# A change to a kernel

A Trainium2 kernel in Tile for eight cores. Each change is traced through the code before it is run; then its result is given, and at the end why.

## The inputs

From the reference program:

~~~python
kernel_name = 'mk_decoder_preln_d1_seqx_r4_88b04d'
~~~

The reference program's inputs, by name, type and shape, before any split over the cores:

~~~text
x: bfloat16 [4, 512, 256]
ctx_1024: bfloat16 [4, 1601, 256]
L0_attn_wq: bfloat16 [256, 256]
L0_attn_bq: bfloat16 [256]
L0_attn_wk: bfloat16 [256, 256]
L0_attn_bk: bfloat16 [256]
L0_attn_wv: bfloat16 [256, 256]
L0_attn_bv: bfloat16 [256]
L0_attn_wo: bfloat16 [256, 256]
L0_attn_bo: bfloat16 [256]
L0_attn_gamma: bfloat16 [256]
L0_attn_beta: bfloat16 [256]
L0_xattn_Wq: bfloat16 [256, 256]
L0_xattn_Wk: bfloat16 [256, 256]
L0_xattn_Wv: bfloat16 [256, 256]
L0_xattn_Wo: bfloat16 [256, 256]
L0_ffn_gate_w: bfloat16 [8, 256]
L0_ffn_w1: bfloat16 [8, 256, 256]
L0_ffn_b1: bfloat16 [8, 256]
L0_ffn_w2: bfloat16 [8, 256, 256]
L0_ffn_b2: bfloat16 [8, 256]
L0_ffn_w3: bfloat16 [8, 256, 256]
L0_ffn_b3: bfloat16 [8, 256]
L0_ffn_sw1: bfloat16 [512, 256]
L0_ffn_sw2: bfloat16 [512, 256]
L0_ffn_sw3: bfloat16 [256, 512]
~~~

## The kernel

This version passes the check below.

~~~python
import numpy as np
import ml_dtypes
import concourse.bass as bass
from concourse import mybir
AF = mybir.ActivationFunctionType
ALU = mybir.AluOpType
AX = mybir.AxisListType
BF = mybir.dt.bfloat16
F32 = mybir.dt.float32
I32 = mybir.dt.int32
ET = mybir.EngineType
WARM = 8
FORCE = False
NK = 1601
NKT = 13
def input_shard_spec():
    return {
        "x": (("core_a", "core_b"), "hbm", None),
        "ctx_1024": (("core_a", "core_b"), None, None),
    }
def kernel(tc, ins, outs):
    nc = tc.nc
    mm = nc.tensor.matmul
    def const(name, arr):
        return nc.inline_tensor(np.ascontiguousarray(arr).astype(ml_dtypes.bfloat16), name=name)
    cst = np.zeros((128, 272))
    cst[:, 0:128] = np.eye(128)
    for jj in range(4):
        cst[jj, 128 + 32 * jj : 160 + 32 * jj] = 1.0
    for p in range(128):
        cst[p, 256 + p // 16] = 1.0
    c_cst = const("c_cst", cst)
    sel_np = np.zeros((16, 16, 128))
    for r in range(16):
        sel_np[r, r, :] = 1.0
    c_sel = const("c_sel", sel_np)
    from contextlib import ExitStack
    with ExitStack() as es:
        es.enter_context(tc.manual_schedule(engines={ET.PE, ET.Activation, ET.DVE, ET.Pool}))
        cp = es.enter_context(tc.sbuf_pool(name="cp", bufs=1))
        wk = es.enter_context(tc.sbuf_pool(name="wk", bufs=2))
        pp = es.enter_context(tc.sbuf_pool(name="pp", bufs=6))
        psS = es.enter_context(tc.psum_pool(name="psS", bufs=2))
        psA = es.enter_context(tc.psum_pool(name="psA", bufs=2))
        psM = es.enter_context(tc.psum_pool(name="psM", bufs=2))
        def T(shape, dt, name):
            return cp.tile(shape, dt, name=name)
        x_sb = T([128, 2, 256], BF, "x_sb")
        nc.sync.dma_start(out=x_sb[:], in_=ins["x"][0].rearrange("(n p) d -> p n d", p=128))
        cst_t = T([128, 272], BF, "cst")
        nc.scalar.dma_start(out=cst_t[:], in_=c_cst[:, :])
        ident = cst_t[:, 0:128]
        S4 = cst_t[0:4, 128:256]
        parm = cst_t[:, 256:264]
        wq = T([128, 2, 256], BF, "wq")
        wkk = T([128, 2, 256], BF, "wkk")
        wv = T([128, 2, 256], BF, "wv")
        bqx = T([1, 256], BF, "bqx")
        bkx = T([1, 256], BF, "bkx")
        bvr = T([4, 64], BF, "bvr")
        sel = T([128, 16, 128], BF, "sel")
        wo = T([64, 4, 256], BF, "wo")
        ones1 = T([1, 128], BF, "ones1")
        nc.gpsimd.memset(ones1[:], 1.0)
        pad = {}
        for nm in ("k0", "q0", "k1", "q1"):
            pad[nm] = T([128, 4, 4, 32], BF, "pad" + nm)
            nc.gpsimd.memset(pad[nm][:, :, :, 16:32], 0.0)
        nc.sync.dma_start(out=wkk[:], in_=ins["L0_attn_wk"][:, :].rearrange("(k p) e -> p k e", p=128))
        nc.scalar.dma_start(out=wq[:], in_=ins["L0_attn_wq"][:, :].rearrange("(k p) e -> p k e", p=128))
        for t, nm in ((bkx, "L0_attn_bk"), (bqx, "L0_attn_bq")):
            nc.gpsimd.dma_start(out=t[:], in_=ins[nm][:].rearrange("(o d) -> o d", o=1))
        nc.scalar.dma_start(out=wv[:], in_=ins["L0_attn_wv"][:, :].rearrange("(k p) e -> p k e", p=128))
        nc.gpsimd.memset(sel[:], 0.0)
        nc.gpsimd.dma_start(out=sel[0:16, :, :], in_=c_sel[:, :, :])
        nc.gpsimd.dma_start(out=bvr[:], in_=ins["L0_attn_bv"][:].rearrange("(j r) -> j r", j=4))
        def tload(name, src, rows, cols):
            t = T([128, cols // 128, rows], BF, name)
            nc.sync.dma_start_transpose(out=t[:], in_=src)
            return t
        WT = {}
        ctxT = T([128, 2, 1616], BF, "ctxT")
        cT1 = T([128, 2, 16], BF, "cT1")
        WT["Wk"] = tload("xWk", ins["L0_xattn_Wk"][:, :], 256, 256)
        nc.sync.dma_start_transpose(out=ctxT[:, :, 0:1600], in_=ins["ctx_1024"][0, 0:1600, :])
        nc.sync.dma_start_transpose(out=cT1[:], in_=ins["ctx_1024"][0, 1585:1601, :])
        WT["Wv"] = tload("xWv", ins["L0_xattn_Wv"][:, :], 256, 256)
        nc.scalar.dma_start(out=wo[:], in_=ins["L0_attn_wo"][:, :].rearrange("(jj r) e -> r jj e", jj=4))
        bo = T([128, 256], BF, "bo")
        gam = T([128, 256], BF, "gam")
        bet = T([128, 256], BF, "bet")
        for t, nm in ((bo, "L0_attn_bo"), (gam, "L0_attn_gamma"), (bet, "L0_attn_beta")):
            nc.scalar.dma_start(out=t[:], in_=ins[nm][:].partition_broadcast(128))
        WT["Wq"] = tload("xWq", ins["L0_xattn_Wq"][:, :], 256, 256)
        WT["Wo"] = tload("xWo", ins["L0_xattn_Wo"][:, :], 256, 256)
        gw = T([8, 256], BF, "gw")
        b1 = T([128, 8, 256], BF, "b1")
        b2 = T([128, 256], BF, "b2")
        b2x = T([128, 256], BF, "b2x")
        nc.gpsimd.memset(b2[:], 0.0)
        b3 = T([128, 8, 256], BF, "b3")
        nc.sync.dma_start(out=gw[:], in_=ins["L0_ffn_gate_w"][:, :])
        nc.sync.dma_start(out=b1[:], in_=ins["L0_ffn_b1"][:, :].partition_broadcast(128))
        nc.sync.dma_start(out=b2[0:8, :], in_=ins["L0_ffn_b2"][:, :])
        nc.sync.dma_start(out=b3[:], in_=ins["L0_ffn_b3"][:, :].partition_broadcast(128))
        sw1T = tload("sw1T", ins["L0_ffn_sw1"][:, :], 512, 256)
        sw2T = tload("sw2T", ins["L0_ffn_sw2"][:, :], 512, 256)
        sw3T = tload("sw3T", ins["L0_ffn_sw3"][:, :], 256, 512)
        w1T = tload("w1T", ins["L0_ffn_w1"][:, :, :].rearrange("e h d -> (e h) d"), 2048, 256)
        w3T = tload("w3T", ins["L0_ffn_w3"][:, :, :].rearrange("e h d -> (e h) d"), 2048, 256)
        w2T = tload("w2T", ins["L0_ffn_w2"][:, :, :].rearrange("e d h -> (e d) h"), 2048, 256)
        mhalf = T([128, 2], F32, "mhalf")
        nc.gpsimd.memset(mhalf[:], -0.5)
        nc.scalar.preload_act_table(AF.Exp)
        warm = T([128, 512], BF, "warm")
        nc.vector.memset(warm[:], 0.0)
        def busy(n, pool=None, tag="m"):
            pw = (pool or psM).tile([128, 512], F32, name=f"pw{n}", tag=tag)
            for _ in range(n):
                mm(pw[:], lhsT=warm[:, 0:128], rhs=warm[:], start=True, stop=True)
        busy(10)
        def fl2(ap):
            return ap.rearrange("p j t -> p (j t)")
        def fl3(ap):
            return ap.rearrange("p a j t -> p (a j t)")
        def ln_scale(stats_srcs, tag):
            n = len(stats_srcs)
            st = wk.tile([128, n, 6], F32, name="st" + tag, tag=f"st{n}")
            mv = wk.tile([128, n, 2], F32, name="mv" + tag, tag=f"mv{n}")
            for i, s in enumerate(stats_srcs):
                nc.vector.bn_stats(st[:, i, :], s)
            for i in range(n):
                nc.vector.bn_aggr(mv[:, i, :], st[:, i, :])
            ve = wk.tile([128, n], F32, name="ve" + tag, tag=f"ve{n}")
            nc.vector.tensor_scalar(ve[:], mv[:, :, 1], 1e-5, None, ALU.add)
            rs = wk.tile([128, n], F32, name="rs" + tag, tag=f"rs{n}")
            nc.gpsimd.tensor_tensor(rs[:], ve[:], mhalf[:, 0:n], ALU.pow)
            return mv, rs
        def layernorm(dst, src, tag):
            mv, rs = ln_scale([src], tag)
            nc.vector.tensor_scalar(dst, src, mv[:, 0, 0:1], rs[:, 0:1], ALU.subtract, ALU.mult)
        def transpose2(src_bf, name, tag="tr"):
            pt = psM.tile([128, 2, 128], BF, name="pt" + name, tag="m")
            for k in range(2):
                nc.tensor.transpose(pt[:, k, :], src_bf[:, k * 128 : (k + 1) * 128], ident)
            o = wk.tile([128, 2, 128], BF, name="tr" + name, tag=tag)
            nc.vector.tensor_copy(o[:], pt[:])
            return o
        z1 = T([128, 2, 256], BF, "z1")
        zT = T([128, 2, 2, 128], BF, "zT")
        mv, rs = ln_scale([x_sb[:, 0, :], x_sb[:, 1, :]], "a")
        for t in range(2):
            nc.vector.tensor_scalar(z1[:, t, :], x_sb[:, t, :], mv[:, t, 0:1], rs[:, t : t + 1], ALU.subtract, ALU.mult)
            pt = psM.tile([128, 2, 128], BF, name=f"pz{t}", tag="m")
            for k in range(2):
                nc.tensor.transpose(pt[:, k, :], z1[:, t, k * 128 : (k + 1) * 128], ident)
            (nc.vector.tensor_copy if t == 0 else nc.scalar.copy)(zT[:, :, t, :], pt[:])
        Qs = T([128, 2, 4, 4, 32], BF, "Qs")
        Ks = T([128, 2, 4, 4, 32], BF, "Ks")
        Qb = T([128, 2, 4, 512], BF, "Qb")
        nc.vector.memset(Qb[:, 0, :, :], 0.0)
        nc.gpsimd.memset(Qb[:, 1, :, :], 0.0)
        prj = {}
        for t in range(2):
            for w, bx, nm in ((wkk, bkx, "k"), (wq, bqx, "q")):
                pq = psS.tile([128, 4, 4, 16], F32, name=f"pq{nm}{t}", tag="s") if t == 0 else psM.tile([128, 4, 4, 16], F32, name=f"pq{nm}{t}", tag="m")
                pqf = pq[:].rearrange("p j a d -> p (j a d)")
                for k in range(2):
                    mm(pqf, lhsT=zT[:, k, t, :], rhs=w[:, k, :], start=(k == 0), stop=False)
                mm(pqf, lhsT=ones1[:], rhs=bx[:], start=False, stop=True)
                prj[nm + str(t)] = pq
            if t == 0:
                busy(4, psA, "acc")
        for t in range(2):
            nc.vector.tensor_copy(pad[f"k{t}"][:, :, :, 0:16], prj[f"k{t}"][:].rearrange("p j a d -> p a j d"))
            nc.scalar.copy(pad[f"q{t}"][:, :, :, 0:16], prj[f"q{t}"][:].rearrange("p j a d -> p a j d"))
            nc.vector.transpose(Ks[:, t, :, :, :].rearrange("p a j t -> p (a j t)"), pad[f"k{t}"][:].rearrange("p a j t -> p (a j t)"))
            nc.vector.transpose(Qs[:, t, :, :, :].rearrange("p a j t -> p (a j t)"), pad[f"q{t}"][:].rearrange("p a j t -> p (a j t)"))
            for b in range(4):
                nc.vector.tensor_copy(Qb[32 * b : 32 * b + 32, t, b, :], fl3(Qs[32 * b : 32 * b + 32, t, :, :, :]))
        busy(6, psA, "acc")
        Vs = T([128, 8, 4, 17], BF, "Vs")
        nc.gpsimd.memset(Vs[:, :, :, 16:17], 1.0)
        Vx = T([128, NKT, 16, 17], BF, "Vx")
        nc.gpsimd.memset(Vx[:, :, :, 16:17], 1.0)
        KT = T([128, 2, NK], BF, "KT")
        def emit_vself():
            pv = psM.tile([128, 8, 4, 16], F32, name="pv", tag="m")
            first = True
            for b in range(8):
                t, g = b // 4, b % 4
                for k in range(2):
                    for jj in range(4):
                        mm(
                            pv[32 * jj : 32 * jj + 32, b, :, :].rearrange("p a d -> p (a d)"),
                            lhsT=zT[:, k, t, 32 * g : 32 * g + 32],
                            rhs=wv[:, k, 64 * jj : 64 * jj + 64],
                            start=(b == 0 and k == 0), stop=False, skip_group_check=True,
                        )
            mm(pv[:].rearrange("p b a d -> p b (a d)"), lhsT=S4, rhs=bvr[:].unsqueeze(1).to_broadcast([4, 8, 64]),
               start=False, stop=True, skip_group_check=True)
            nc.vector.tensor_copy(Vs[:, :, :, 0:16], pv[:])
        def kv_units():
            def kunit(c):
                n0, n1 = c * 512, min(NK, c * 512 + 512)
                if c == 3:
                    nc.gpsimd.tensor_copy(ctxT[:, :, 1600:1601], cT1[:, :, 15:16])
                for hb in range(2):
                    pk = psM.tile([128, 512], F32, name=f"pk{c}{hb}", tag="m")
                    for k in range(2):
                        mm(pk[:, 0 : n1 - n0], lhsT=WT["Wk"][:, k, hb * 128 : hb * 128 + 128],
                           rhs=ctxT[:, k, n0:n1], start=(k == 0), stop=(k == 1))
                        if k == 0:
                            yield (n1 - n0) * 0.52
                    nc.vector.tensor_copy(KT[:, hb, n0:n1], pk[:, 0 : n1 - n0])
                    yield (n1 - n0) * 0.52
            def vunit(kt):
                n0, n1 = kt * 128, min(NK, kt * 128 + 128)
                pv2 = psM.tile([128, 256], F32, name=f"pvx{kt}", tag="m")
                for k in range(2):
                    mm(pv2[0 : n1 - n0, :], lhsT=ctxT[:, k, n0:n1], rhs=WT["Wv"][:, k, :],
                       start=(k == 0), stop=(k == 1))
                nc.vector.tensor_copy(
                    Vx[0 : n1 - n0, kt, :, 0:16],
                    pv2[0 : n1 - n0, :].rearrange("p (h d) -> p h d", d=16))
            for c in range(4):
                yield from kunit(c)
                for kt in range(4 * c, min(NKT, 4 * c + 4)):
                    vunit(kt)
                    yield 270
        cur = [None]
        def idle(n):
            while n > 0 and cur[0] is not None:
                a = cur[0].acc[:]
                a = a.rearrange("p b a d -> p (b a d)") if len(a.shape) == 4 else a.rearrange("p h d -> p (h d)")
                mm(a, lhsT=warm[:, 0:128], rhs=warm[:, 0:272], start=False, stop=False, skip_group_check=True)
                n -= 272
        good = T([128, 4], F32, "good")
        x1 = [T([128, 256], F32, f"x1_{t}") for t in range(2)]
        x2 = [T([128, 256], F32, f"x2_{t}") for t in range(2)]
        o_sb = T([128, 2, 256], BF, "o_sb")
        def softmax_out(acc, n, nm, gcol, shifted):
            den = wk.tile([128, n], F32, name="den" + nm, tag="den")
            nc.vector.tensor_copy(den[:], acc[:, :, 16])
            rec = wk.tile([128, n], F32, name="rec" + nm, tag="rec")
            nc.vector.reciprocal(rec[:], den[:])
            cx = wk.tile([128, 256], BF, name="cx" + nm, tag="cx")
            nc.vector.tensor_tensor(cx[:].rearrange("p (n d) -> p n d", d=16), acc[:, :, 0:16], rec[:].unsqueeze(2).to_broadcast([128, n, 16]), ALU.mult)
            def count():
                lo = wk.tile([128, n], F32, name="lo" + nm, tag="lo")
                nc.vector.tensor_scalar(lo[:], den[:], 1e-30, None, ALU.is_ge)
                hi = wk.tile([128, n], F32, name="hi" + nm, tag="hi")
                nc.vector.scalar_tensor_tensor(hi[:], den[:], 1e30, lo[:], ALU.is_le, ALU.mult)
                nc.vector.tensor_reduce(good[:, gcol : gcol + 1], hi[:], AX.X, ALU.add)
            return cx, (None if shifted else count)
        def neg_max_rows(mx, nm):
            nm_bf = wk.tile([128, 16], BF, name="nmx" + nm, tag="nmx")
            nc.vector.tensor_scalar(nm_bf[:], mx, -1.0, None, ALU.mult)
            pt = psM.tile([16, 128], BF, name="pnm" + nm, tag="m")
            nc.tensor.transpose(pt[:], nm_bf[:], ident)
            r = wk.tile([16, 128], BF, name="nmr" + nm, tag="nmr")
            nc.vector.tensor_copy(r[:], pt[:])
            return r
        class Self:
            def __init__(self, t, nm, shifted=False):
                self.t, self.nm, self.nmr, self.shifted = t, nm, None, shifted
            def maxes(self):
                t, nm = self.t, self.nm
                mx = wk.tile([128, 16], F32, name="mx" + nm, tag="mx")
                for b in range(4):
                    for ap in range(4):
                        pm = psM.tile([128, 512], F32, name=f"pm{nm}{b}{ap}", tag="m")
                        mm(pm[:], lhsT=fl2(Qs[32 * b : 32 * b + 16, t, ap, :, :]), rhs=fl3(Ks[32 * b : 32 * b + 16, t, :, :, :]), start=True, stop=True)
                        nc.vector.reduce_max(mx[:, 4 * b + ap : 4 * b + ap + 1], pm[:], AX.X)
                self.nmr = neg_max_rows(mx[:], nm)
            def steps(self):
                t, nm = self.t, self.nm
                self.acc = psA.tile([128, 4, 4, 17], F32, name="acc" + nm, tag="acc")
                out = []
                for a in range(4):
                    pair = {}
                    for bp in range(2):
                        out.append(self.step(a, bp, pair))
                return out
            def step(self, a, bp, pair):
                t, nm = self.t, self.nm
                def score():
                    ps = psS.tile([128, 2, 512], F32, name=f"ps{nm}{a}{bp}", tag="s")
                    for bb in range(2):
                        b = 2 * bp + bb
                        mm(ps[:, bb, :], lhsT=fl2(Ks[:, t, a, :, :]), rhs=Qb[:, t, b, :],
                           start=True, stop=not self.shifted, skip_group_check=True)
                        if self.shifted:
                            for ap in range(4):
                                mm(ps[:, bb, 128 * ap : 128 * ap + 128], lhsT=sel[0:16, 4 * b + ap, :], rhs=self.nmr[:],
                                   start=False, stop=(ap == 3), skip_group_check=True)
                    P = pp.tile([128, 2, 512], BF, name=f"P{nm}{a}{bp}", tag="P")
                    nc.scalar.activation(P[:], ps[:], AF.Exp, scale=0.25)
                    pair[bp] = P
                def av():
                    P = pair[bp]
                    for bb in range(2):
                        b = 2 * bp + bb
                        for ap in range(4):
                            mm(self.acc[:, b, ap, :], lhsT=P[:, bb, 128 * ap : 128 * ap + 128], rhs=Vs[:, 4 * t + b, a, :],
                               start=(a == 0 and b == 0 and ap == 0), stop=(a == 3), skip_group_check=True)
                return score, av
            def post(self):
                t, nm = self.t, self.nm
                zb = wk.tile([128, 256], F32, name="zb" + nm, tag="zb")
                nc.gpsimd.tensor_tensor(zb[:], z1[:, t, :], bo[:], ALU.add)
                xb = wk.tile([128, 256], F32, name="xb" + nm, tag="xb")
                nc.gpsimd.tensor_tensor(xb[:], x_sb[:, t, :], bet[:], ALU.add)
                cx, count = softmax_out(self.acc[:].rearrange("p b a d -> p (b a) d"), 16, nm, t, self.shifted)
                yield
                cxv = cx[:].rearrange("p (b c) -> p b c", b=4)
                pt = psM.tile([64, 4, 4, 32], BF, name="ptc" + nm, tag="m")
                for b in range(4):
                    nc.tensor.transpose(fl2(pt[:, b, :, :]), cxv[:, b, :], ident)
                cT = wk.tile([64, 4, 4, 32], BF, name="cT" + nm, tag="cT")
                nc.vector.tensor_copy(cT[:].rearrange("p j b t -> p b j t"), pt[:])
                if count:
                    count()
                yield
                po = psM.tile([128, 256], F32, name="po" + nm, tag="m")
                for jj in range(4):
                    mm(po[:], lhsT=fl2(cT[:, jj, :, :]), rhs=wo[:, jj, :], start=(jj == 0), stop=(jj == 3))
                r = wk.tile([128, 256], F32, name="r" + nm, tag="r")
                nc.vector.tensor_tensor(r[:], po[:], zb[:], ALU.add)
                mv, rs = ln_scale([r[:]], "b" + nm)
                yield
                r2 = wk.tile([128, 256], F32, name="r2" + nm, tag="r2")
                nc.vector.scalar_tensor_tensor(r2[:], r[:], mv[:, 0, 0:1], gam[:], ALU.subtract, ALU.mult)
                nc.vector.scalar_tensor_tensor(x1[t][:], r2[:], rs[:, 0:1], xb[:], ALU.mult, ALU.add)
                mv, rs = ln_scale([x1[t][:]], "c" + nm)
                yield
                z2 = wk.tile([128, 256], BF, name="z2" + nm, tag="z2")
                nc.vector.tensor_scalar(z2[:], x1[t][:], mv[:, 0, 0:1], rs[:, 0:1], ALU.subtract, ALU.mult)
                yield
                if t == 0 and not self.shifted:
                    idle(1536)
                zt = transpose2(z2, "z2" + nm)
                yield
                if t == 0 and not self.shifted:
                    idle(512)
                pq = psM.tile([128, 2, 128], F32, name="pqx" + nm, tag="m")
                for hb in range(2):
                    for k in range(2):
                        mm(pq[:, hb, :], lhsT=WT["Wq"][:, k, hb * 128 : hb * 128 + 128], rhs=zt[:, k, :],
                           start=(k == 0), stop=(k == 1), skip_group_check=True)
                self.Qm = Qm = wk.tile([128, 2, 8, 128], BF, name="Qm" + nm, tag="Qm")
                qc = wk.tile([128, 2, 128], BF, name="qc" + nm, tag="qc")
                nc.vector.tensor_copy(qc[:], pq[:])
                for hb in range(2):
                    for u in range(2):
                        nc.vector.tensor_tensor(Qm[:, hb, 4 * u : 4 * u + 4, :], qc[:, hb, :].unsqueeze(1).to_broadcast([128, 4, 128]),
                                                parm[:, 4 * u : 4 * u + 4].unsqueeze(2).to_broadcast([128, 4, 128]), ALU.mult)
                yield
        class Cross:
            def __init__(self, t, nm, src, shifted=False):
                self.t, self.nm, self.src, self.shifted, self.nmr = t, nm, src, shifted, None
            def maxes(self):
                nm, Qm = self.nm, self.src.Qm
                mx = wk.tile([128, 16], F32, name="mxx" + nm, tag="mx")
                m4 = wk.tile([128, 16, 4], F32, name="m4" + nm, tag="m4")
                for h in range(16):
                    hb = h // 8
                    for c in range(4):
                        n0, n1 = c * 512, min(NK, c * 512 + 512)
                        pm = psM.tile([128, 512], F32, name=f"pmx{nm}{h}{c}", tag="m")
                        mm(pm[:, 0 : n1 - n0], lhsT=Qm[:, hb, h % 8, :], rhs=KT[:, hb, n0:n1], start=True, stop=True)
                        nc.vector.reduce_max(m4[:, h, c : c + 1], pm[:, 0 : n1 - n0], AX.X)
                nc.vector.reduce_max(mx[:], m4[:], AX.X)
                self.nmr = neg_max_rows(mx[:], "x" + nm)
            def steps(self):
                self.acc = psA.tile([128, 16, 17], F32, name="accx" + self.nm, tag="acc")
                out = []
                for kt in range(NKT):
                    pair = {}
                    out += [self.step(kt, hb, pair) for hb in range(2)]
                return out
            def step(self, kt, hb, pair):
                nm = self.nm
                n0, n1 = kt * 128, min(NK, kt * 128 + 128)
                nk = n1 - n0
                def score():
                    Qm = self.src.Qm
                    ps = psS.tile([128, 8, 128], F32, name=f"psx{nm}{kt}{hb}", tag="s")
                    for u in range(2):
                        mm(ps[0:nk, 4 * u : 4 * u + 4, :], lhsT=KT[:, hb, n0:n1], rhs=Qm[:, hb, 4 * u : 4 * u + 4, :],
                           start=True, stop=not self.shifted, skip_group_check=True)
                    if self.shifted:
                        for i in range(8):
                            mm(ps[0:nk, i, :], lhsT=sel[0:16, 8 * hb + i, 0:nk], rhs=self.nmr[:], start=False, stop=True, skip_group_check=True)
                    P = pp.tile([128, 8, 128], BF, name=f"Px{nm}{kt}{hb}", tag="P")
                    nc.scalar.activation(P[0:nk], ps[0:nk], AF.Exp, scale=0.25)
                    pair[hb] = P
                def av():
                    for i in range(8):
                        h = 8 * hb + i
                        mm(self.acc[:, h, :], lhsT=pair[hb][0:nk, i, :], rhs=Vx[0:nk, kt, h, :],
                           start=(kt == 0 and h == 0), stop=(kt == NKT - 1), skip_group_check=True)
                return score, av
            def post(self):
                t, nm = self.t, self.nm
                cx, count = softmax_out(self.acc[:], 16, "x" + nm, 2 + t, self.shifted)
                yield
                if t == 1 and not self.shifted:
                    busy(4, psS, "s")
                ct = transpose2(cx, "cx" + nm)
                if count:
                    count()
                yield
                if t == 1 and not self.shifted:
                    busy(2, psS, "s")
                po = psM.tile([128, 256], F32, name="pox" + nm, tag="m")
                for k in range(2):
                    mm(po[:], lhsT=ct[:, k, :], rhs=WT["Wo"][:, k, :], start=(k == 0), stop=(k == 1))
                nc.vector.tensor_tensor(x2[t][:], po[:], x1[t][:], ALU.add)
        gT = T([128, 2, 8], BF, "gT")
        def emit_gate_t():
            nc.gpsimd.tensor_scalar(b2x[:], b2[:], 2.0, 0.0, ALU.mult, ALU.add)
            pg = psM.tile([128, 2, 8], BF, name="pg", tag="m")
            for k in range(2):
                nc.tensor.transpose(pg[:, k, :], gw[:, k * 128 : k * 128 + 128], cst_t[0:8, 0:8])
            nc.vector.tensor_copy(gT[:], pg[:])
        def ffn(t, nm, tail):
            cnt = [0]
            def bank(shape, name, dt=F32):
                cnt[0] += 1
                if tail and cnt[0] % 2:
                    return psS.tile(shape, dt, name=name, tag="s")
                return psM.tile(shape, dt, name=name, tag="m")
            z3 = wk.tile([128, 256], BF, name="z3" + nm, tag="z3")
            mv, rs = ln_scale([x2[t][:]], "d" + nm)
            if tail:
                busy(8, psS, "s")
            yield
            nc.vector.tensor_scalar(z3[:], x2[t][:], mv[:, 0, 0:1], rs[:, 0:1], ALU.subtract, ALU.mult)
            yield
            zt = transpose2(z3, "z3" + nm, tag="zt3")
            yield
            pl = psM.tile([128, 8], F32, name="pl" + nm, tag="m")
            for k in range(2):
                mm(pl[:], lhsT=zt[:, k, :], rhs=gT[:, k, :], start=(k == 0), stop=(k == 1))
            lg = wk.tile([128, 8], F32, name="lg" + nm, tag="lg")
            nc.vector.tensor_copy(lg[:], pl[:])
            m8 = wk.tile([128, 8], F32, name="m8" + nm, tag="m8")
            nc.vector.max(m8[:], lg[:])
            ls = wk.tile([128, 8], F32, name="ls" + nm, tag="ls")
            nc.vector.tensor_scalar(ls[:], lg[:], m8[:, 0:1], None, ALU.subtract)
            msk = wk.tile([128, 8], F32, name="msk" + nm, tag="msk")
            nc.vector.tensor_scalar(msk[:], lg[:], m8[:, 1:2], None, ALU.is_ge)
            ex = wk.tile([128, 8], F32, name="ex" + nm, tag="ex")
            sm = wk.tile([128, 1], F32, name="sm" + nm, tag="sm")
            nc.scalar.activation(ex[:], ls[:], AF.Exp, accum_out=sm[:])
            def proj(name, w, c0):
                pu = bank([128, 512], name)
                for k in range(2):
                    mm(pu[:], lhsT=zt[:, k, :], rhs=w[:, k, c0 : c0 + 512], start=(k == 0), stop=(k == 1))
                    if k == 0:
                        yield 262
                return pu
            pu = yield from proj(f"pu{nm}0", sw1T, 0)
            yield 262
            pus = {}
            if tail:
                pus[0] = yield from proj(f"ph{nm}0", w1T, 0)
            DM = wk.tile([128, 8, 128], BF, name="DM" + nm, tag="DM")
            for e in range(8):
                nc.gpsimd.tensor_scalar(DM[:, e, :], ident, msk[:, e : e + 1], 0.5, ALU.mult, ALU.mult)
            rsm = wk.tile([128, 1], F32, name="rsm" + nm, tag="rsm")
            nc.vector.reciprocal(rsm[:], sm[:])
            w8 = wk.tile([128, 8], F32, name="w8" + nm, tag="w8")
            nc.vector.scalar_tensor_tensor(w8[:], ex[:], rsm[:], msk[:], ALU.mult, ALU.mult)
            ths = wk.tile([128, 512], BF, name="ths" + nm, tag="th")
            nc.scalar.activation(ths[:], pu[:], AF.Tanh, scale=0.5)
            yield
            g1 = wk.tile([128, 512], BF, name="g1" + nm, tag="g1")
            nc.vector.scalar_tensor_tensor(g1[:], ths[:], 1.0, pu[:], ALU.add, ALU.mult)
            yacc = psA.tile([128, 256], F32, name="y" + nm, tag="acc")
            us, h2s, hTs, x3s, prs = {}, {}, {}, {}, {}
            def up(ep):
                ph = pus[ep] if ep in pus else (yield from proj(f"ph{nm}{ep}", w1T, 512 * ep))
                u = wk.tile([128, 2, 256], BF, name=f"u{nm}{ep}", tag="u")
                for e in range(2):
                    nc.vector.scalar_tensor_tensor(u[:, e, :], ph[:, 256 * e : 256 * e + 256], w8[:, 2 * ep + e : 2 * ep + e + 1], b1[:, 2 * ep + e, :], ALU.mult, ALU.add)
                th = wk.tile([128, 512], BF, name=f"th{nm}{ep}", tag="th")
                uf = u[:].rearrange("p e h -> p (e h)")
                nc.scalar.activation(th[:], uf, AF.Tanh, scale=0.5)
                us[ep] = (th, uf)
                yield 262
            def act(ep):
                th, uf = us[ep]
                h2s[ep] = wk.tile([128, 2, 2, 128], BF, name=f"hh{nm}{ep}", tag="hh")
                nc.vector.scalar_tensor_tensor(h2s[ep][:].rearrange("p e m h -> p (e m h)"), th[:], 1.0, uf, ALU.add, ALU.mult)
            def gate(ep):
                p3 = yield from proj(f"p3{nm}{ep}", w3T, 512 * ep)
                x3s[ep] = wk.tile([128, 2, 256], BF, name=f"x3{nm}{ep}", tag="x3")
                for e in range(2):
                    ee = 2 * ep + e
                    if tail:
                        xt = wk.tile([128, 256], BF, name=f"xt{nm}{ee}", tag=f"xt{e}")
                        nc.scalar.mul(xt[:], p3[:, 256 * e : 256 * e + 256], w8[:, ee : ee + 1])
                        nc.gpsimd.tensor_tensor(x3s[ep][:, e, :], xt[:], b3[:, ee, :], ALU.add)
                    else:
                        nc.vector.scalar_tensor_tensor(x3s[ep][:, e, :], p3[:, 256 * e : 256 * e + 256], w8[:, ee : ee + 1], b3[:, ee, :], ALU.mult, ALU.add)
                yield 262
            def flip(src, nm2, copy):
                pt = bank([128, 4, 128], nm2, BF)
                for m in range(4):
                    nc.tensor.transpose(pt[:, m, :], src[:, m, :], ident)
                o = wk.tile([128, 4, 128], BF, name="o" + nm2, tag="flip")
                copy(o[:], pt[:])
                return o
            def turn(ep):
                hTs[ep] = flip(h2s[ep][:].rearrange("p e m h -> p (e m) h"), f"hT{nm}{ep}", nc.scalar.copy if tail else nc.vector.tensor_copy)
                yield 280
            def down(ep):
                p2 = bank([128, 2, 256], f"p2{nm}{ep}")
                for e in range(2):
                    ee = 2 * ep + e
                    mm(p2[:, e, :], lhsT=sel[:, ee, :], rhs=b2x[:], start=(e == 0), stop=False, skip_group_check=True)
                    for m in range(2):
                        mm(p2[:, e, :], lhsT=hTs[ep][:, 2 * e + m, :], rhs=w2T[:, m, 256 * ee : 256 * ee + 256], start=False, stop=(m == 1), skip_group_check=True)
                    if e == 0:
                        yield 393
                prs[ep] = wk.tile([128, 2, 256], BF, name=f"pr{nm}{ep}", tag="pr")
                nc.vector.tensor_tensor(prs[ep][:], p2[:], x3s[ep][:], ALU.mult)
                yield 393
            def total(ep):
                for e in range(2):
                    mm(yacc[:], lhsT=DM[:, 2 * ep + e, :], rhs=prs[ep][:, e, :], start=False, stop=(ep == 3 and e == 1), skip_group_check=True)
                yield 262
            yield from up(0)
            pu2 = yield from proj(f"pu{nm}1", sw2T, 0)
            act(0)
            g2 = wk.tile([128, 4, 128], BF, name="g2" + nm, tag="g2")
            nc.vector.scalar_tensor_tensor(g2[:].rearrange("p m t -> p (m t)"), pu2[:], 0.5, g1[:], ALU.mult, ALU.mult)
            yield 262
            yield from gate(0)
            yield from turn(0)
            gt = flip(g2, f"gt{nm}", nc.scalar.copy if tail else nc.vector.tensor_copy)
            yield 280
            yield from up(1)
            for m in range(4):
                mm(yacc[:], lhsT=gt[:, m, :], rhs=sw3T[:, m, :], start=(m == 0), stop=False, skip_group_check=True)
            act(1)
            yield 524
            for ep in range(4):
                yield from down(ep)
                if ep + 1 < 4:
                    yield from gate(ep + 1)
                    yield from turn(ep + 1)
                if ep + 2 < 4:
                    yield from up(ep + 2)
                yield from total(ep)
                if ep + 2 < 4:
                    act(ep + 2)
            nc.vector.tensor_tensor(o_sb[:, t, :], yacc[:], x2[t][:], ALU.add)
        def drain(g):
            for _ in g:
                pass
        sa = [Self(t, f"s{t}") for t in range(2)]
        xa = [Cross(t, f"x{t}", sa[t]) for t in range(2)]
        plan = {0: sa[0], 8: sa[1], 16: xa[0], 42: xa[1]}
        steps, chains, bulk = [], [], []
        total_steps = 68
        def get_step(i):
            if i in plan:
                steps.extend(plan[i].steps())
            return steps[i]
        def advance(lst):
            g = lst[0]
            try:
                return next(g) or 0
            except StopIteration:
                lst.pop(0)
                return None
        bulk.append(kv_units())
        get_step(0)[0]()
        emit_vself()
        get_step(1)[0]()
        credit = 0
        for i in range(total_steps):
            if i + 2 < total_steps:
                if i + 2 == 16:
                    while len(chains):
                        advance(chains)
                    idle(1024)
                if i + 2 == 42:
                    while len(chains):
                        advance(chains)
                    while len(bulk):
                        advance(bulk)
                get_step(i + 2)[0]()
            steps[i][1]()
            if i - 1 in plan:
                cur[0] = plan[i - 1]
            if i == 7:
                chains.append(sa[0].post())
            if i == 15:
                chains.append(sa[1].post())
            if i == 30:
                emit_gate_t()
            if i == 41:
                def chain0():
                    yield from xa[0].post()
                    yield from ffn(0, "f0", False)
                chains.append(chain0())
            credit = min(credit + (250 if i < 42 else 420), 700)
            if chains:
                c = advance(chains)
                credit -= 150 if not c else c
                if i >= 42:
                    while chains and c is not None and c > 0 and credit > 250:
                        c = advance(chains)
                        credit -= c or 150
            while bulk and credit > 0:
                credit -= advance(bulk) or 0
        cur[0] = None
        for f in chains + bulk:
            drain(f)
        drain(xa[1].post())
        drain(ffn(1, "f1", True))
        gs = wk.tile([128, 1], F32, name="gs", tag="gs")
        nc.vector.tensor_reduce(gs[:], good[:], AX.X, ALU.add)
        gb = wk.tile([128, 1], BF, name="gb", tag="gb")
        nc.vector.tensor_copy(gb[:], gs[:])
        ones = T([128, 1], BF, "ones")
        nc.vector.memset(ones[:], 1.0)
        pgd = psM.tile([1, 1], F32, name="pgd", tag="m")
        mm(pgd[:], lhsT=gb[:], rhs=ones[:], start=True, stop=True)
        fl = T([1, 1], I32, "fl")
        nc.vector.tensor_scalar(fl[:], pgd[:], 64.0 * 128.0 - 0.5, None, ALU.is_lt if not FORCE else ALU.is_ge)
        reg = nc.values_load(fl[0:1, 0:1], min_val=0, max_val=1, skip_runtime_bounds_check_because="it is the output of a comparison")
        with tc.If(reg != 0):
            for t in range(2):
                s_ = Self(t, f"q{t}", True)
                s_.maxes()
                for sc, av in s_.steps():
                    sc()
                    av()
                drain(s_.post())
                c_ = Cross(t, f"p{t}", s_, True)
                c_.maxes()
                for sc, av in c_.steps():
                    sc()
                    av()
                drain(c_.post())
                drain(ffn(t, f"g{t}", False))
        every = T([128, 8, 512], BF, "every")
        with tc.collective(replica_groups=[list(range(8))], shared_outs=[every[:]], sems=1) as cc:
            (recv,) = cc.sems
            cc.remote_dma_broadcast_einops(every[:], o_sb[:].rearrange("p a b -> p (a b)"), remote_sem=recv, repeat="R p f -> S p R f")
            cc.wait_inc(recv, 16, acquire=[every[:]])
        nc.sync.dma_start(
            out=outs[0][:, :, :].rearrange("b s d -> (b s) d").rearrange("(r n p) d -> p r n d", p=128, n=2),
            in_=every[:].rearrange("p r (n d) -> p r n d", n=2))
~~~

## The check

Each version is built for the chip and then run in the instruction-level simulator with its race detector on. The run must end, and the outputs must be finite and agree with the reference within bounds. A version can fail by a data race, a semaphore race, a deadlock, NaN or inf, wrong values, a read of memory that it has not written, or a refusal by the build. The simulator fills memory that was never written with NaN and refuses most reads of bytes that still belong to an earlier tile. Tile gives a tile its slot at its first write; tiles of one tag take their slots in the order in which the code first writes them, while other ready work may be reordered; a deadlock over slots is found when the kernel is built.

## Change 1, to the kernel above

~~~diff
--- before.py
+++ after.py
@@ -46,7 +46,12 @@
         def T(shape, dt, name):
             return cp.tile(shape, dt, name=name)
         x_sb = T([128, 2, 256], BF, "x_sb")
-        nc.sync.dma_start(out=x_sb[:], in_=ins["x"][0].rearrange("(n p) d -> p n d", p=128))
+        xv = ins["x"][0].rearrange("(n p) d -> p n d", p=128)
+        nc.sync.dma_start(out=x_sb[:, 0, :], in_=xv[:, 0, :])
+        warm = T([128, 512], BF, "warm")
+        nc.vector.memset(warm[:], 0.0)
+        mhalf = T([128, 2], F32, "mhalf")
+        nc.gpsimd.memset(mhalf[:], -0.5)
         cst_t = T([128, 272], BF, "cst")
         nc.scalar.dma_start(out=cst_t[:], in_=c_cst[:, :])
         ident = cst_t[:, 0:128]
@@ -55,25 +60,28 @@
         wq = T([128, 2, 256], BF, "wq")
         wkk = T([128, 2, 256], BF, "wkk")
         wv = T([128, 2, 256], BF, "wv")
-        bqx = T([1, 256], BF, "bqx")
-        bkx = T([1, 256], BF, "bkx")
+        bqx = T([128, 256], BF, "bqx")
+        bkx = T([128, 256], BF, "bkx")
         bvr = T([4, 64], BF, "bvr")
         sel = T([128, 16, 128], BF, "sel")
         wo = T([64, 4, 256], BF, "wo")
-        ones1 = T([1, 128], BF, "ones1")
-        nc.gpsimd.memset(ones1[:], 1.0)
+        ones1 = T([128, 128], BF, "ones1")
+        nc.gpsimd.memset(bkx[:], 0.0)
+        nc.gpsimd.memset(bqx[:], 0.0)
+        nc.vector.memset(ones1[:], 0.0)
+        nc.vector.memset(ones1[0:1, :], 1.0)
         pad = {}
         for nm in ("k0", "q0", "k1", "q1"):
             pad[nm] = T([128, 4, 4, 32], BF, "pad" + nm)
-            nc.gpsimd.memset(pad[nm][:, :, :, 16:32], 0.0)
+            nc.vector.memset(pad[nm][:, :, :, 16:32], 0.0)
         nc.sync.dma_start(out=wkk[:], in_=ins["L0_attn_wk"][:, :].rearrange("(k p) e -> p k e", p=128))
         nc.scalar.dma_start(out=wq[:], in_=ins["L0_attn_wq"][:, :].rearrange("(k p) e -> p k e", p=128))
         for t, nm in ((bkx, "L0_attn_bk"), (bqx, "L0_attn_bq")):
-            nc.gpsimd.dma_start(out=t[:], in_=ins[nm][:].rearrange("(o d) -> o d", o=1))
+            nc.gpsimd.dma_start(out=t[0:1, :], in_=ins[nm][:].rearrange("(o d) -> o d", o=1))
         nc.scalar.dma_start(out=wv[:], in_=ins["L0_attn_wv"][:, :].rearrange("(k p) e -> p k e", p=128))
-        nc.gpsimd.memset(sel[:], 0.0)
-        nc.gpsimd.dma_start(out=sel[0:16, :, :], in_=c_sel[:, :, :])
-        nc.gpsimd.dma_start(out=bvr[:], in_=ins["L0_attn_bv"][:].rearrange("(j r) -> j r", j=4))
+        nc.sync.dma_start(out=x_sb[:, 1, :], in_=xv[:, 1, :])
+        nc.scalar.dma_start(out=bvr[:], in_=ins["L0_attn_bv"][:].rearrange("(j r) -> j r", j=4))
+        nc.scalar.preload_act_table(AF.Exp)
         def tload(name, src, rows, cols):
             t = T([128, cols // 128, rows], BF, name)
             nc.sync.dma_start_transpose(out=t[:], in_=src)
@@ -85,23 +93,21 @@
         nc.sync.dma_start_transpose(out=ctxT[:, :, 0:1600], in_=ins["ctx_1024"][0, 0:1600, :])
         nc.sync.dma_start_transpose(out=cT1[:], in_=ins["ctx_1024"][0, 1585:1601, :])
         WT["Wv"] = tload("xWv", ins["L0_xattn_Wv"][:, :], 256, 256)
-        nc.scalar.dma_start(out=wo[:], in_=ins["L0_attn_wo"][:, :].rearrange("(jj r) e -> r jj e", jj=4))
+        WT["Wq"] = tload("xWq", ins["L0_xattn_Wq"][:, :], 256, 256)
+        WT["Wo"] = tload("xWo", ins["L0_xattn_Wo"][:, :], 256, 256)
+        nc.sync.dma_start(out=wo[:], in_=ins["L0_attn_wo"][:, :].rearrange("(jj r) e -> r jj e", jj=4))
         bo = T([128, 256], BF, "bo")
         gam = T([128, 256], BF, "gam")
         bet = T([128, 256], BF, "bet")
         for t, nm in ((bo, "L0_attn_bo"), (gam, "L0_attn_gamma"), (bet, "L0_attn_beta")):
-            nc.scalar.dma_start(out=t[:], in_=ins[nm][:].partition_broadcast(128))
-        WT["Wq"] = tload("xWq", ins["L0_xattn_Wq"][:, :], 256, 256)
-        WT["Wo"] = tload("xWo", ins["L0_xattn_Wo"][:, :], 256, 256)
+            nc.sync.dma_start(out=t[:], in_=ins[nm][:].partition_broadcast(128))
         gw = T([8, 256], BF, "gw")
         b1 = T([128, 8, 256], BF, "b1")
         b2 = T([128, 256], BF, "b2")
         b2x = T([128, 256], BF, "b2x")
-        nc.gpsimd.memset(b2[:], 0.0)
         b3 = T([128, 8, 256], BF, "b3")
         nc.sync.dma_start(out=gw[:], in_=ins["L0_ffn_gate_w"][:, :])
         nc.sync.dma_start(out=b1[:], in_=ins["L0_ffn_b1"][:, :].partition_broadcast(128))
-        nc.sync.dma_start(out=b2[0:8, :], in_=ins["L0_ffn_b2"][:, :])
         nc.sync.dma_start(out=b3[:], in_=ins["L0_ffn_b3"][:, :].partition_broadcast(128))
         sw1T = tload("sw1T", ins["L0_ffn_sw1"][:, :], 512, 256)
         sw2T = tload("sw2T", ins["L0_ffn_sw2"][:, :], 512, 256)
@@ -109,16 +115,11 @@
         w1T = tload("w1T", ins["L0_ffn_w1"][:, :, :].rearrange("e h d -> (e h) d"), 2048, 256)
         w3T = tload("w3T", ins["L0_ffn_w3"][:, :, :].rearrange("e h d -> (e h) d"), 2048, 256)
         w2T = tload("w2T", ins["L0_ffn_w2"][:, :, :].rearrange("e d h -> (e d) h"), 2048, 256)
-        mhalf = T([128, 2], F32, "mhalf")
-        nc.gpsimd.memset(mhalf[:], -0.5)
-        nc.scalar.preload_act_table(AF.Exp)
-        warm = T([128, 512], BF, "warm")
-        nc.vector.memset(warm[:], 0.0)
         def busy(n, pool=None, tag="m"):
             pw = (pool or psM).tile([128, 512], F32, name=f"pw{n}", tag=tag)
             for _ in range(n):
                 mm(pw[:], lhsT=warm[:, 0:128], rhs=warm[:], start=True, stop=True)
-        busy(10)
+        busy(11)
         def fl2(ap):
             return ap.rearrange("p j t -> p (j t)")
         def fl3(ap):
@@ -148,58 +149,68 @@
             return o
         z1 = T([128, 2, 256], BF, "z1")
         zT = T([128, 2, 2, 128], BF, "zT")
-        mv, rs = ln_scale([x_sb[:, 0, :], x_sb[:, 1, :]], "a")
-        for t in range(2):
-            nc.vector.tensor_scalar(z1[:, t, :], x_sb[:, t, :], mv[:, t, 0:1], rs[:, t : t + 1], ALU.subtract, ALU.mult)
+        Qs = T([128, 2, 4, 4, 32], BF, "Qs")
+        Ks = T([128, 2, 4, 4, 32], BF, "Ks")
+        Qb = T([128, 2, 4, 512], BF, "Qb")
+        Vs = T([128, 8, 4, 17], BF, "Vs")
+        Vx = T([128, NKT, 16, 17], BF, "Vx")
+        KT = T([128, 2, NK], BF, "KT")
+        nc.vector.memset(Qb[:, 0, :, :], 0.0)
+        parmf = T([128, 8], F32, "parmf")
+        def qk_self(t):
+            mv, rs = ln_scale([x_sb[:, t, :]], f"a{t}")
+            nc.vector.tensor_scalar(z1[:, t, :], x_sb[:, t, :], mv[:, 0, 0:1], rs[:, 0:1], ALU.subtract, ALU.mult)
+            if t == 0:
+                nc.gpsimd.memset(Vs[:, :, :, 16:17], 1.0)
+                nc.gpsimd.tensor_copy(parmf[:], parm)
+                nc.gpsimd.memset(Qb[:, 1, :, :], 0.0)
+                nc.gpsimd.memset(Vx[:, :, :, 16:17], 1.0)
+                nc.gpsimd.memset(sel[:], 0.0)
+                nc.gpsimd.dma_start(out=sel[0:16, :, :], in_=c_sel[:, :, :])
+                nc.gpsimd.memset(b2[:], 0.0)
+                nc.gpsimd.dma_start(out=b2[0:8, :], in_=ins["L0_ffn_b2"][:, :])
+                nc.gpsimd.tensor_scalar(b2x[:], b2[:], 2.0, 0.0, ALU.mult, ALU.add)
+            yield
             pt = psM.tile([128, 2, 128], BF, name=f"pz{t}", tag="m")
             for k in range(2):
                 nc.tensor.transpose(pt[:, k, :], z1[:, t, k * 128 : (k + 1) * 128], ident)
-            (nc.vector.tensor_copy if t == 0 else nc.scalar.copy)(zT[:, :, t, :], pt[:])
-        Qs = T([128, 2, 4, 4, 32], BF, "Qs")
-        Ks = T([128, 2, 4, 4, 32], BF, "Ks")
-        Qb = T([128, 2, 4, 512], BF, "Qb")
-        nc.vector.memset(Qb[:, 0, :, :], 0.0)
-        nc.gpsimd.memset(Qb[:, 1, :, :], 0.0)
-        prj = {}
-        for t in range(2):
+            nc.vector.tensor_copy(zT[:, :, t, :], pt[:])
+            if t == 0:
+                busy(2, psA, "acc")
+            yield
             for w, bx, nm in ((wkk, bkx, "k"), (wq, bqx, "q")):
-                pq = psS.tile([128, 4, 4, 16], F32, name=f"pq{nm}{t}", tag="s") if t == 0 else psM.tile([128, 4, 4, 16], F32, name=f"pq{nm}{t}", tag="m")
+                pq = psM.tile([128, 4, 4, 16], F32, name=f"pq{nm}{t}", tag="m")
                 pqf = pq[:].rearrange("p j a d -> p (j a d)")
                 for k in range(2):
                     mm(pqf, lhsT=zT[:, k, t, :], rhs=w[:, k, :], start=(k == 0), stop=False)
                 mm(pqf, lhsT=ones1[:], rhs=bx[:], start=False, stop=True)
-                prj[nm + str(t)] = pq
-            if t == 0:
-                busy(4, psA, "acc")
-        for t in range(2):
-            nc.vector.tensor_copy(pad[f"k{t}"][:, :, :, 0:16], prj[f"k{t}"][:].rearrange("p j a d -> p a j d"))
-            nc.scalar.copy(pad[f"q{t}"][:, :, :, 0:16], prj[f"q{t}"][:].rearrange("p j a d -> p a j d"))
-            nc.vector.transpose(Ks[:, t, :, :, :].rearrange("p a j t -> p (a j t)"), pad[f"k{t}"][:].rearrange("p a j t -> p (a j t)"))
-            nc.vector.transpose(Qs[:, t, :, :, :].rearrange("p a j t -> p (a j t)"), pad[f"q{t}"][:].rearrange("p a j t -> p (a j t)"))
+                (nc.vector.tensor_copy if t or nm == "k" else nc.scalar.copy)(pad[f"{nm}{t}"][:, :, :, 0:16], pq[:].rearrange("p j a d -> p a j d"))
+            yield
+            for dst, nm in ((Ks, "k"), (Qs, "q")):
+                nc.vector.transpose(dst[:, t, :, :, :].rearrange("p a j t -> p (a j t)"), pad[f"{nm}{t}"][:].rearrange("p a j t -> p (a j t)"))
+            if t:
+                yield
             for b in range(4):
                 nc.vector.tensor_copy(Qb[32 * b : 32 * b + 32, t, b, :], fl3(Qs[32 * b : 32 * b + 32, t, :, :, :]))
-        busy(6, psA, "acc")
-        Vs = T([128, 8, 4, 17], BF, "Vs")
-        nc.gpsimd.memset(Vs[:, :, :, 16:17], 1.0)
-        Vx = T([128, NKT, 16, 17], BF, "Vx")
-        nc.gpsimd.memset(Vx[:, :, :, 16:17], 1.0)
-        KT = T([128, 2, NK], BF, "KT")
-        def emit_vself():
-            pv = psM.tile([128, 8, 4, 16], F32, name="pv", tag="m")
-            first = True
-            for b in range(8):
-                t, g = b // 4, b % 4
+            yield
+        def vself(t):
+            pv = psM.tile([128, 4, 4, 16], F32, name=f"pv{t}", tag="m")
+            for g in range(4):
                 for k in range(2):
                     for jj in range(4):
                         mm(
-                            pv[32 * jj : 32 * jj + 32, b, :, :].rearrange("p a d -> p (a d)"),
+                            pv[32 * jj : 32 * jj + 32, g, :, :].rearrange("p a d -> p (a d)"),
                             lhsT=zT[:, k, t, 32 * g : 32 * g + 32],
                             rhs=wv[:, k, 64 * jj : 64 * jj + 64],
-                            start=(b == 0 and k == 0), stop=False, skip_group_check=True,
+                            start=(g == 0 and k == 0), stop=False, skip_group_check=True,
                         )
-            mm(pv[:].rearrange("p b a d -> p b (a d)"), lhsT=S4, rhs=bvr[:].unsqueeze(1).to_broadcast([4, 8, 64]),
+            mm(pv[:].rearrange("p b a d -> p b (a d)"), lhsT=S4, rhs=bvr[:].unsqueeze(1).to_broadcast([4, 4, 64]),
                start=False, stop=True, skip_group_check=True)
-            nc.vector.tensor_copy(Vs[:, :, :, 0:16], pv[:])
+            nc.vector.tensor_copy(Vs[:, 4 * t : 4 * t + 4, :, 0:16], pv[:])
+        for _ in qk_self(0):
+            pass
+        busy(7, psA, "acc")
+        done = {"k": 0, "v": 0}
         def kv_units():
             def kunit(c):
                 n0, n1 = c * 512, min(NK, c * 512 + 512)
@@ -213,6 +224,7 @@
                         if k == 0:
                             yield (n1 - n0) * 0.52
                     nc.vector.tensor_copy(KT[:, hb, n0:n1], pk[:, 0 : n1 - n0])
+                    done["k"] = n1 if hb else done["k"]
                     yield (n1 - n0) * 0.52
             def vunit(kt):
                 n0, n1 = kt * 128, min(NK, kt * 128 + 128)
@@ -223,6 +235,7 @@
                 nc.vector.tensor_copy(
                     Vx[0 : n1 - n0, kt, :, 0:16],
                     pv2[0 : n1 - n0, :].rearrange("p (h d) -> p h d", d=16))
+                done["v"] = n1
             for c in range(4):
                 yield from kunit(c)
                 for kt in range(4 * c, min(NKT, 4 * c + 4)):
@@ -337,8 +350,10 @@
                 z2 = wk.tile([128, 256], BF, name="z2" + nm, tag="z2")
                 nc.vector.tensor_scalar(z2[:], x1[t][:], mv[:, 0, 0:1], rs[:, 0:1], ALU.subtract, ALU.mult)
                 yield
+                yield
+                yield
                 if t == 0 and not self.shifted:
-                    idle(1536)
+                    idle(1024)
                 zt = transpose2(z2, "z2" + nm)
                 yield
                 if t == 0 and not self.shifted:
@@ -349,11 +364,14 @@
                         mm(pq[:, hb, :], lhsT=WT["Wq"][:, k, hb * 128 : hb * 128 + 128], rhs=zt[:, k, :],
                            start=(k == 0), stop=(k == 1), skip_group_check=True)
                 self.Qm = Qm = wk.tile([128, 2, 8, 128], BF, name="Qm" + nm, tag="Qm")
-                qc = wk.tile([128, 2, 128], BF, name="qc" + nm, tag="qc")
-                nc.vector.tensor_copy(qc[:], pq[:])
+                if t == 0:
+                    for i in range(4):
+                        nc.scalar.mul(Qm[:, 0, i, :], pq[:, 0, :], parmf[:, i : i + 1])
                 for hb in range(2):
                     for u in range(2):
-                        nc.vector.tensor_tensor(Qm[:, hb, 4 * u : 4 * u + 4, :], qc[:, hb, :].unsqueeze(1).to_broadcast([128, 4, 128]),
+                        if t == 0 and hb == 0 and u == 0:
+                            continue
+                        nc.vector.tensor_tensor(Qm[:, hb, 4 * u : 4 * u + 4, :], pq[:, hb, :].unsqueeze(1).to_broadcast([128, 4, 128]),
                                                 parm[:, 4 * u : 4 * u + 4].unsqueeze(2).to_broadcast([128, 4, 128]), ALU.mult)
                 yield
         class Cross:
@@ -419,7 +437,6 @@
                 nc.vector.tensor_tensor(x2[t][:], po[:], x1[t][:], ALU.add)
         gT = T([128, 2, 8], BF, "gT")
         def emit_gate_t():
-            nc.gpsimd.tensor_scalar(b2x[:], b2[:], 2.0, 0.0, ALU.mult, ALU.add)
             pg = psM.tile([128, 2, 8], BF, name="pg", tag="m")
             for k in range(2):
                 nc.tensor.transpose(pg[:, k, :], gw[:, k * 128 : k * 128 + 128], cst_t[0:8, 0:8])
@@ -567,6 +584,10 @@
         steps, chains, bulk = [], [], []
         total_steps = 68
         def get_step(i):
+            if 16 <= i < 42:
+                n1 = min(NK, ((i - 16) // 2 + 1) * 128)
+                while min(done["k"], done["v"]) < n1:
+                    advance(bulk)
             if i in plan:
                 steps.extend(plan[i].steps())
             return steps[i]
@@ -577,14 +598,23 @@
             except StopIteration:
                 lst.pop(0)
                 return None
+        def first():
+            yield from qk_self(1)
+            vself(1)
+            yield
+        chains.append(first())
         bulk.append(kv_units())
         get_step(0)[0]()
-        emit_vself()
+        vself(0)
         get_step(1)[0]()
         credit = 0
         for i in range(total_steps):
             if i + 2 < total_steps:
+                if i + 2 == 8:
+                    while len(chains):
+                        advance(chains)
                 if i + 2 == 16:
+                    steps[i][1]()
                     while len(chains):
                         advance(chains)
                     idle(1024)
@@ -594,7 +624,8 @@
                     while len(bulk):
                         advance(bulk)
                 get_step(i + 2)[0]()
-            steps[i][1]()
+            if i != 14:
+                steps[i][1]()
             if i - 1 in plan:
                 cur[0] = plan[i - 1]
             if i == 7:
@@ -608,15 +639,15 @@
                     yield from xa[0].post()
                     yield from ffn(0, "f0", False)
                 chains.append(chain0())
-            credit = min(credit + (250 if i < 42 else 420), 700)
+            credit = min(credit + (350 if i < 8 else 250 if i < 42 else 420), 700)
             if chains:
                 c = advance(chains)
-                credit -= 150 if not c else c
+                credit -= (0 if i < 8 else 100) if not c else c
                 if i >= 42:
                     while chains and c is not None and c > 0 and credit > 250:
                         c = advance(chains)
                         credit -= c or 150
-            while bulk and credit > 0:
+            while bulk and credit > 0 and not 8 <= i < 15:
                 credit -= advance(bulk) or 0
         cur[0] = None
         for f in chains + bulk:
~~~

### Trace

1. Hunks in order.
 - `x_sb` loads as two half DMAs. `warm` and `mhalf` move up.
 - `bqx`, `bkx` and `ones1` grow to 128 partitions with zero fill. The `pad` memsets move to DVE.
 - `bvr` moves to the scalar queue; `sel` and `b2` loads move into `qk_self(0)`. `wo`, `bo`, `gam`, `bet` move to sync. `busy(11)`.
 - `qk_self(t)` replaces the straight prologue; all `pq` tiles use psM tag "m". `parmf` is new.
 - `vself(t)` replaces `emit_vself`; `done` counts KT/Vx progress.
 - `post`: two more yields, `idle(1024)`, `qc` removed, ACT writes four `Qm` blocks for t=0. `b2x` moves earlier.
 - `get_step` advances `bulk`; chain `first()` is added; a flush at i=6; av of step 14 runs before the flush at i=14; credits change; bulk pauses for 8 <= i < 15.

2. Bias matmul: `mm(pqf, lhsT=ones1[:], rhs=bx[:], ...)` now contracts 128 rows. Does any row hold unwritten bytes or add extra terms? `ones1` is zeroed, then row 0 is set to 1.0. `bkx`/`bqx` are zeroed in full by Pool, then row 0 arrives by `nc.gpsimd.dma_start(out=t[0:1, :], ...)`. Rows 1..127 give 0·0, so the sum is the bias. Tile tracks the overlap of memset, DMA and matmul.

3. Moved loads.
 - `x_sb[:, 0, :]` is written before `qk_self(0)` and half 1 before the chain; both DMAs precede every reader.
 - `sel` is zeroed on 128 partitions and rows 0..15 loaded, inside the t==0 branch that the `for _ in qk_self(0)` loop executes; its first reader is in `down`.
 - `b2`: memset, DMA of rows 0..7, then `b2x`, all before `down`.
 - Pool waits at `b2x` for that DMA before the pow of t=1, but the DMA waits only for the b2 memset, so no cycle forms.
 - `Vs` and `Vx` ones columns, `Qb[:, 1]` and `parmf` are written in the same branch, ahead of every reader.

4. `qk_self` PSUM slots. psM has two slots. `pz` is copied out in its own section; `pqk` is written and copied, then `pqq`. Could an open `pk`, left across the yield between its k=0 and k=1 matmuls, starve the chain? `pk` holds one slot and each chain tile takes the other, with its copy emitted before the next chain tile's first write. The copies do not depend on `pk`, so progress holds. `pv1` and the `post` tiles follow the same pattern.

5. `vself`: `pv` is [128,4,4,16] F32, 1024 bytes, one bank. For g=0, k=0 `start` is set in each of four jj quadrants. The Trainium skill (PSUM page) states that first_mm clears the bank on the written quadrants only, so four quadrants each get one clear.
 - g=0, k=1 adds; g=1, k=0 finds clear bits in its columns and overwrites; g=3, k=1 adds.
 - The S4 matmul adds [4,4,64] bias to 256 columns. The copy goes to `Vs[:, 4*t : 4*t+4]`: 0..3, then 4..7.

6. Order of t=1 work. `first()` yields five times in `qk_self(1)`, then once after `vself(1)`. One advance happens at each of i=0..5. At i=6, `if i + 2 == 8` empties chains before `get_step(8)[0]()`. So Ks, Qb and Vs for t=1 are emitted before score 8 and av 8. At i=7 `sa[0].post()` is appended after av 7, when its acc is complete.

7. Cross reads. Can score 16 read KT before bulk writes it, now that bulk pauses for i=8..14? `get_step(16)` needs n1=128; it advances until `done["k"]` reaches 512 and `done["v"]` 128. Middle: i=28 gives (12//2+1)·128=896. Last: i=41 gives min(1601,1664)=1601. `done["k"]` becomes 1601 at c=3 and `done["v"]` 1601 at kt=12, before the generator's end, so `advance` never indexes an empty list. Both KT and Vx are therefore emitted before their readers. The while loop runs before any psS tile of that step is touched, and no chain then holds a psM tile across a yield, since `ffn` enters only at i=41.

8. Step 14 reorder: at i=14 `steps[i][1]()` runs, chains flush, `idle(1024)`, score 16, then `if i != 14` skips the second call. Av 14 therefore runs once; its P was produced at i=12.
 - `post` of sa[0] advances at i=7..13, seven times: the fifth emits z2, the sixth and seventh are the added yields. The flush does idle, transpose and Qm, so Qm of xa[0] exists before score 16.
 - `cur[0]` became sa[1] at i=9, so idle adds `warm` zeros to the live sa[1] acc.
 - Suspicion: av 14 has a=3, so columns of b=0,1 already saw `stop=True`, and idle adds to them with start=False. The bits are set, so zero is added; the skill says last_mm behaves like 0x0, and `skip_group_check=True` is on all of these matmuls. Values stay.

9. psA slots: the busy tiles, then accs0, accs1, accx0, accx1, y. accx0's first write is av 16; accs0 was read by `softmax_out` at i=7, so its slot frees. accx1 is first written at i=42, after the i=40 flush. `y` follows far into ffn, once `xa[0].post` has read accx0. No cycle.

10. Qm for t==0: ACT `nc.scalar.mul(Qm[:, 0, i, :], pq[:, 0, :], parmf[:, i : i + 1])` covers hb 0, i 0..3; the `continue` skips only that block on DVE. The rest, hb0 u1 and hb1 u0, u1, are written by DVE. All 16 blocks are filled.
 - DVE takes one PSUM input (`pq`) and one SBUF input (`parm`), which is legal. ACT and DVE read the same bank: Tile serializes two engines on one bank of a tensor.
 - `parm` is 0 or 1, so dropping the bf16 `qc` step leaves the same rounding. Self t=1 still gets all four DVE blocks.

11. Space: the [1, N] tiles already reserved their bytes on every partition; `parmf` adds a little and `qc` goes away, so growth is negative or trivial. PSUM stays 4 + 2 + 2 banks. Pool works only on SBUF in the added lines (`parmf`, memsets), so no PSUM operand reaches it. All plain transposing DMAs remain on sync.

12. Forecast: no place ends in a failure. The riskiest new access is the cross steps' read of KT and Vx under the paused bulk; `while min(done["k"], done["v"]) < n1:` closes it. Second is idle after a stop, which adds zero under set bits. The version should pass.

Verdict before the run: it passes the check (chance of passing: 88 in 100).

### Result

The version passed the check.

## Why change 1 passed

A near version read memory that it had not written, or went out of bounds:

~~~text
concourse.bass_interp.WorkerFailure: Worker process crashed during simulation: 1 (exit code 1), 2 (exit code 1), 3 (exit code 1), 4 (exit code 1), 5 (exit code 1), 6 (exit code 1), 7 (exit code 1), 8 (exit code 1)
Worker 1 raised RuntimeError: Attempt to read data for sbuf tensor KT_209 (id: 50) accessed memory that's uninitialized
(The other workers' errors are in this exception's `raised`, and on stderr.)
~~~

From that version to this one:

~~~diff
--- before.py
+++ after.py
@@ -211,4 +211,5 @@
             pass
         busy(7, psA, "acc")
+        done = {"k": 0, "v": 0}
         def kv_units():
             def kunit(c):
@@ -224,4 +225,5 @@
                             yield (n1 - n0) * 0.52
                     nc.vector.tensor_copy(KT[:, hb, n0:n1], pk[:, 0 : n1 - n0])
+                    done["k"] = n1 if hb else done["k"]
                     yield (n1 - n0) * 0.52
             def vunit(kt):
@@ -234,4 +236,5 @@
                     Vx[0 : n1 - n0, kt, :, 0:16],
                     pv2[0 : n1 - n0, :].rearrange("p (h d) -> p h d", d=16))
+                done["v"] = n1
             for c in range(4):
                 yield from kunit(c)
@@ -582,4 +585,8 @@
         total_steps = 68
         def get_step(i):
+            if 16 <= i < 42:
+                n1 = min(NK, ((i - 16) // 2 + 1) * 128)
+                while min(done["k"], done["v"]) < n1:
+                    advance(bulk)
             if i in plan:
                 steps.extend(plan[i].steps())
@@ -633,8 +640,8 @@
                     yield from ffn(0, "f0", False)
                 chains.append(chain0())
-            credit = min(credit + (250 if i < 42 else 420), 700)
+            credit = min(credit + (350 if i < 8 else 250 if i < 42 else 420), 700)
             if chains:
                 c = advance(chains)
-                credit -= 150 if not c else c
+                credit -= (0 if i < 8 else 100) if not c else c
                 if i >= 42:
                     while chains and c is not None and c > 0 and credit > 250:
~~~

The weak place is the cross phase. `while bulk and credit > 0 and not 8 <= i < 15` stops the KV projection for seven trips, while scores from step 16 on read `KT[:, hb, n0:n1]`.

The near version had that pause but the old credits and no guard. Counting its credit, four bulk advances run by i=6, so only KT columns 0..511 are written. Four `vunit`s follow by i=18, then one `kunit(1)` advance at i=21, which stops before its copy. At i=22 `get_step(24)` scores kt 4 and reads KT columns 512..639, unwritten. That fits the message's uninitialized `KT_209`; the step is likely, since the message does not name it. The deciding rule is Tile's: it orders a read only after writes already emitted.

Here `while min(done["k"], done["v"]) < n1: advance(bulk)` would emit whatever KT and Vx columns are still missing, up to the tile, before each cross score of `xa[0]`. For kt 4 it asks 640. The larger credit alone already covers this step: eleven advances run by i=7, and the i=15 trip finishes `kunit(1)`, making `done["k"]` 1024. Counted on, the whole projection is emitted by i=31, always ahead of the next score's need, so the guard's loop never advances here; it only makes coverage independent of the credit arithmetic. The earlier kernel had no pause, so its bulk could run in any trip with credit left.

The trace in hindsight. The forecast was right. Step 7 decided it, by tying each cross score of `xa[0]` to `done` and finding the guard.

Step 7 has one false detail: for `get_step(16)`, "it advances until `done["k"]` reaches 512 and `done["v"]` 128". With 350 credit per trip, by the end of i=7 `done["k"]` and `done["v"]` are both 512, so that loop makes no advance at all. Nor does it advance at any later tile, because the credit stays ahead of every score. Step 12's statement that the loop closes the risk therefore holds as a guarantee; in this run the larger credit does the work. The conclusion that KT and Vx are emitted before their readers stands.

The pass settles the doubts about slots (steps 4, 9), idle after stop (step 8) and the `b2x` wait (step 3) for the simulator; no chip run shows them.

To carry over. When background work that fills a buffer is paused or paced by a credit counter, count its emitted columns against each reader's need at the first tile past a chunk boundary, and look for a guard that forces emission.
